# A change to a kernel

A Trainium2 kernel in raw Bass. Each change is traced through the code before it is run; then its result is given, and at the end why.

## The inputs

From the reference program:

~~~python
kernel_name = 'mk_decoder_postln_d1_seqx_r4_15b2f5'
~~~

The reference program's inputs, by name, type and shape:

~~~text
x: float32 [16, 256, 256]
ctx_1024: float32 [16, 120, 256]
L0_attn_attention_mask: int32 [4, 1024]
L0_attn_Wq: float32 [256, 256]
L0_attn_bq: float32 [256]
L0_attn_Wqa: float32 [256, 256]
L0_attn_bqa: float32 [256]
L0_attn_Wk: float32 [256, 256]
L0_attn_bk: float32 [256]
L0_attn_Wka: float32 [256, 256]
L0_attn_bka: float32 [256]
L0_attn_Wv: float32 [256, 256]
L0_attn_bv: float32 [256]
L0_attn_gamma: float32 [256]
L0_attn_beta: float32 [256]
L0_xattn_w_sim: float32 [768]
L0_xattn_b_sim: float32 [1]
L0_xattn_W_qv: float32 [1024, 256]
L0_xattn_b_qv: float32 [256]
L0_ffn_ln1_g: float32 [256]
L0_ffn_ln1_b: float32 [256]
L0_ffn_ln2_g: float32 [256]
L0_ffn_ln2_b: float32 [256]
L0_ffn_Wq: float32 [256, 256]
L0_ffn_bq: float32 [256]
L0_ffn_Wk: float32 [256, 256]
L0_ffn_bk: float32 [256]
L0_ffn_Wv: float32 [256, 256]
L0_ffn_bv: float32 [256]
L0_ffn_Wo: float32 [256, 256]
L0_ffn_bo: float32 [256]
L0_ffn_Wr: float32 [256, 8]
L0_ffn_br: float32 [8]
L0_ffn_e_w1: float32 [8, 256, 1024]
L0_ffn_e_b1: float32 [8, 1024]
L0_ffn_e_w2: float32 [8, 1024, 256]
L0_ffn_e_b2: float32 [8, 256]
~~~

## The kernel

This version passes the check below. Parts that the changes do not touch are left out, as marked.

~~~python
from contextlib import ExitStack
import concourse.bass as bass
from concourse import mybir
F32 = mybir.dt.float32
F32R = mybir.dt.float32r
I32 = mybir.dt.int32
BF16 = mybir.dt.bfloat16
ALU = mybir.AluOpType
ACT = mybir.ActivationFunctionType
AX = mybir.AxisListType
P = 128
B, S, D = 16, 256, 256
T = B * S
NT = T // P
TB = 4
BLK = TB * P
NBLK = T // BLK
# ... lines 18 to 21 left out
E, F = 8, 1024
FT = F // P
EPS = 1e-5
TE = 256
PAD = TE
CAP = T
# ... lines 28 to 30 left out
MATS = ["Wq", "Wk", "Wv", "Wqa", "Wka", "Wf0", "Wf1", "Wf2", "Wf3", "fWq", "fWk", "fWv", "fWo"]
N_GATED = 5
class Count:
    def __init__(self, sem, per):
        self.sem, self.per = sem, per
    def at(self, it, k=None):
        return it * self.per + (self.per if k is None else k)
# ... lines 38 to 44 left out
def decoder_kernel(nc, x, ctx_in, mats_in, cols_in, rows_in, wr_in, ident_in, tri_in, mask_in, lower_in,
                   slots_in, ids_in, unused_in, zeros_in, w1_in, w2_in, eb1_in, eb2_in, out):
    with ExitStack() as stack:
        def sb(name, shape, dt=F32):
            return stack.enter_context(nc.sbuf_tensor(name, shape, dt))
        def signal(name, per=1):
            return Count(stack.enter_context(nc.semaphore(name)), per)
        ps = stack.enter_context(nc.psum_tensor("ps", [P, 8, 512], F32))
        def pair(bank):
            return ps[:, bank:bank + 2, :].rearrange("p b (t d) -> p (b t) d", t=2)
        def wait_apart(eng, *waits):
            waits = [(sem, value if isinstance(value, int) else eng.to_reg(value)) for sem, value in waits]
# ... lines 57 to 59 left out
        def scatter(pool, js, sem):
            for j in js:
                pool.indirect_dma_start(lists, bass.IndirectOffsetOnAxis(dst[:, j:j + 1], 0), pairs[:, j, :], None).then_inc(sem, 16)
        def tile_of(bank, t):
            return ps[:, bank + t // 2, (t % 2) * D:(t % 2 + 1) * D]
        h_rows = nc.dram_tensor("h_rows", (T + PAD, D), F32, kind="Internal").ap()
        r_rows = nc.dram_tensor("r_rows", (T + PAD, D), F32, kind="Internal").ap()
        lists = nc.dram_tensor("lists", (E * CAP + SPARE, 2), I32, kind="Internal").ap()
        cols = sb("cols_sb", [P, len(COLS), KC])
        ident = sb("ident_sb", [P, P])
        raw = sb("raw_weights", [P, KC * F + FT * D])
# ... lines 71 to 77 stand in the diff
        eps_t = sb("eps_half", [P, TB])
        def load_expert(sp, e):
            sp.dma_start(raw[:, 0:KC * F].rearrange("p (k f) -> p k f", k=KC),
# ... lines 81 to 86 stand in the diff
            def fsig(name, per=1):
                return Count(front.enter_context(nc.semaphore(name)), per)
            mats = fb("mats_sb", [P, len(MATS), KC, D])
            rows = fb("rows_sb", [P, sum(ROWS.values())])
            wr = fb("wr_sb", [P, KC, E])
# ... lines 92 to 98 stand in the diff
            W = {n: mats[:, i] for i, n in enumerate(MATS)}
            col = {n: (lambda kc, i=i: cols[:, i, kc:kc + 1]) for i, n in enumerate(COLS)}
# ... lines 101 to 111 left out
            hT = fb("hT", [P, KC, BLK])
            qT = fb("qT", [P, KC, BLK])
            kT = fb("kT", [P, KC, BLK])
# ... lines 115 to 121 left out
            x1T = fb("x1T", [P, KC, BLK])
# ... lines 123 to 126 left out
            chT = fb("cross_hT", [P, KC, BLK])
# ... lines 128 to 132 left out
            AT = fb("AT", [C, BLK])
# ... lines 134 to 144 left out
            qz = fb("q_even_odd", [P, 2, KC, BLK])
            skT = fb("self_kT", [P, KC, BLK])
# ... lines 147 to 156 left out
            oT = fb("oT", [P, KC, BLK])
            at_ = fb("a_tok", [P, TB, D])
# ... lines 159 to 165 stand in the diff
            rsm = fb("router_sum", [P, TB])
# ... lines 167 to 173 stand in the diff
            ids = fb("ids_sb", [P, TB])
            rm = fb("router_mask", [P, TB, E], BF16)
# ... lines 176 to 278 left out
            rl_nm = fsig("rl_nm")
            rl_exp = fsig("rl_exp", TB)
# ... lines 281 to 292 stand in the diff
            pos_sb = fsig("pos_sb", 2)
            slot_a = fsig("slot_a")
# ... lines 295 to 297 left out
            scattered = fsig("scattered", 16 * TB * E)
            lists_free = fsig("lists_free")
# ... lines 300 to 306 stand in the diff
                free = SLOTS - 8
                if slot < free:
                    return CROSS + (62 - CROSS) * (slot + 1) // free - 1
                return Y_END - 1 if slot == SLOTS - 1 else min(62 + slot - free, Y_END - 2)
            def blocks(eng, attention, project, route, gated, cross):
                def one_pass(it, has_attention=True, has_behind=True, has_gated=True, has_cross=True):
# ... lines 313 to 315 left out
                    steps = [n for n in range(X_END) if (has_behind if n < GATED or n >= ROUTE else has_gated)]
# ... lines 317 to 322 left out
                eng.wait_ge(rest_loaded.sem, 16 * NREST)
# ... lines 324 to 326 left out
                with eng.Fori(1, NBLK - 2) as it:
                    one_pass(it)
                one_pass(NBLK - 2, has_gated=False)
                one_pass(NBLK - 1, has_gated=False, has_cross=False)
                one_pass(NBLK, has_attention=False, has_gated=False, has_cross=False)
# ... lines 332 to 334 left out
            def stats(eng, norm, b, n, src):
                per = norm.out.per
                for t in range(TB):
                    eng.bn_stats(norm.parts[:, t, :], src[:, t, :]).then_inc(norm.stat_done.sem, 1)
                for t in range(TB):
                    wait_apart(eng, (norm.stat_done.sem, b * per + n * TB + t + 1))
                    eng.bn_aggr(norm.mv[:, t, :], norm.parts[:, t, :]).then_inc(norm.mv_done.sem, 1)
                eng.wait_ge(norm.mv_done.sem, b * per + n * TB + TB)
                eng.tensor_scalar(norm.ve[:, :], norm.mv[:, :, 1], EPS, None, ALU.add).then_inc(norm.ve_done.sem, 1)
            def normalize(eng, norm, b, n, src, dst):
                eng.wait_ge(norm.rstd_done.sem, norm.rstd_done.at(b, n + 1))
                for t in range(TB):
                    eng.tensor_scalar(dst[:, t, :], src[:, t, :], norm.mv[:, t, 0:1], norm.rstd[:, t:t + 1],
                                      ALU.subtract, ALU.mult).then_inc(norm.out.sem, 1)
# ... lines 349 to 359 left out
            def evacuate(eng, it, g):
                eng.wait_ge(pT_ps.sem, pT_ps.at(it, g + 1))
# ... lines 362 to 368 stand in the diff
                sp.dma_start(xt[:, :, :], x[0:TB].rearrange("t p d -> p t d")).then_inc(x_in.sem, 16)
                sp.dma_start(ident[:, :], ident_in).then_inc(c_loaded.sem, 16)
                sp.dma_start(slots[:, :, :], slots_in).then_inc(c_loaded.sem, 16)
                for i in range(len(MATS)):
                    if i == N_GATED:
                        sp.dma_start(tri[:, :, :], tri_in).then_inc(c_loaded.sem, 16)
                        sp.dma_start(rows[:, :], rows_in).then_inc(c_loaded.sem, 16)
                    sp.dma_start(mats[:, i], mats_in[i].rearrange("(k p) n -> p k n", p=P))\
                        .then_inc((c_loaded if i < N_GATED else rest_loaded).sem, 16)
# ... lines 378 to 384 stand in the diff
                sp.dma_start(h_rows[T:T + PAD, :], zeros_in).then_inc(lists_set.sem, 16)
                sp.dma_start(r_rows[T:T + PAD, :], zeros_in).then_inc(lists_set.sem, 16)
                sp.dma_start(ctx[:, :, :], ctx_in[0:SB].rearrange("b c d -> c b d")).then_inc(ctx_in_.sem, 16)
                def load_x(b):
                    sp.wait_ge(a_sum.sem, a_sum.at(b - 1))
                    sp.dma_start(xt[:, :, :], x[bass.ds(b * TB, TB)].rearrange("t p d -> p t d")).then_inc(x_in.sem, 16)
                def load_context(b):
                    sp.wait_ge(hq_ps.sem, hq_ps.at(b - 1))
                    sp.dma_start(ctx[:, :, :], ctx_in[bass.ds(b * SB, SB)].rearrange("b c d -> c b d")).then_inc(ctx_in_.sem, 16)
                def store_h(b):
# ... lines 395 to 402 stand in the diff
                    load_context(b)
# ... lines 404 to 415 stand in the diff
                sp.wait_ge(lists_set.sem, 48)
                sp.wait_ge(h_out.sem, 16 * NBLK)
                sp.wait_ge(r_out.sem, 16 * NBLK)
            @block.gpsimd
            def _(pool):
# ... lines 421 to 435 left out
                def keep(b):
                    pool.wait_ge(lnc.out.sem, lnc.out.at(b, TB))
                    if not (isinstance(b, int) and b == 0):
                        pool.wait_ge(acc_xa.sem, acc_xa.at(b - 1))
                    pool.tensor_tensor(xb[:, :, :], x2[:, :, :], over_tiles(row["bo"]), ALU.add).then_inc(kept.sem, 1)
                    pool.tensor_copy(xr[:, :, :], x2[:, :, :]).then_inc(kept.sem, 1)
                def project(b):
                    yield 3
# ... lines 444 to 449 stand in the diff
                        keep(b + 1)
                def route(b):
                    yield ROUTE
                    if isinstance(b, int) and b == NBLK - 3:
# ... lines 454 to 456 left out
                    if isinstance(b, int) and b < NBLK - 1:
                        enlist(b)
                        free(b)
                def gated(b, has_behind):
                    if isinstance(b, int) and b == 2:
# ... lines 462 to 470 left out
                    pool.tensor_tensor(hn[:, :, :], lg[:, :, :], xt[:, :, :], ALU.add).then_inc(a_sum.sem, 1)
# ... lines 472 to 475 left out
                def cross(b):
# ... lines 477 to 480 left out
                    pool.tensor_tensor(x1b[:, :, :], x1[:, :, :], over_tiles(row["bqv"]), ALU.add).then_inc(x1b_sb.sem, 1)
# ... lines 482 to 487 left out
            def _(act):
# ... lines 489 to 515 left out
                def cross(b):
                    yield 40
                    act.wait_ge(cT_ps.sem, cT_ps.at(b))
                    act.activation(cT[:, :, :], ps[:, Y, 0:KC * SB * C].rearrange("p (k c) -> p k c", k=KC), ACT.Copy).then_inc(cT_sb.sem, 1)
                    act.wait_ge(x1T_ps.sem, x1T_ps.at(b, 1))
                    act.activation(x1T[:, 0, :], ps[:, Y + 1, :], ACT.Copy).then_inc(x1T_sb.sem, 1)
                    yield 42
                    act.wait_ge(x1T_ps.sem, x1T_ps.at(b))
                    act.activation(x1T[:, 1, :], ps[:, Y, :], ACT.Copy).then_inc(x1T_sb.sem, 1)
# ... lines 525 to 531 left out
                    act.activation(AT[:, :], ps[0:C, Y, :], ACT.Copy).then_inc(AT_sb.sem, 1)
# ... lines 533 to 536 left out
                    for mc in range(KC):
                        act.wait_ge(hq_ps.sem, hq_ps.at(b, mc + 1))
                        act.activation(hqT[:, mc, :], ps[:, Y + mc, :], ACT.Copy).then_inc(hqT_sb.sem, 1)
# ... lines 540 to 549 left out
                def attention(it):
                    for g in range(G + 2):
# ... lines 552 to 563 left out
                        if 1 <= g <= G and by_act(g - 1):
                            evacuate(act, it, g - 1)
                            act.activation(PT[:, (g - 1) % 3, :], ps[:, 2, :], ACT.Copy).then_inc(pT1_sb.sem, 1)
                        yield
                def project(b):
                    yield 1
                    for kc in range(KC):
                        act.wait_ge(oT_ps.sem, oT_ps.at(b, kc + 1))
                        act.activation(oT[:, kc, :], ps[:, X + kc, :], ACT.Copy).then_inc(oT_sb.sem, 1)
                def route(b):
                    yield 31
                    scaled(b, h2T_ps, X, h2T, "g2", "b2", h2T_sb)
                    yield 34
# ... lines 577 to 585 stand in the diff
                dve.wait_ge(c_loaded.sem, 16 * NLOAD)
                dve.memset(taken[:, :], 0.0).then_inc(consts.sem, 1)
                dve.tensor_copy(dst[:, :], slots[:, 0, :]).then_inc(listed.sem, 2)
                dve.memset(pairs[:, :, :], 0).then_inc(listed.sem, 2)
                dve.tensor_copy(identb[:, :], ident[:, :]).then_inc(consts.sem, 1)
                for eo, n in enumerate(("even", "odd")):
                    i = COLS.index(n)
                    dve.tensor_scalar(qscale[:, eo, :], cols[:, i, :], HD ** -0.5, None, ALU.mult).then_inc(consts.sem, 1)
                dve.wait_ge(consts.sem, 4)
                for eo in range(2):
                    for kc in range(KC):
                        dve.tensor_tensor(qbias[:, eo, kc:kc + 1], qscale[:, eo, kc:kc + 1], col["fbq"](kc), ALU.mult).then_inc(consts.sem, 1)
                def feature_logits(b, n, bias):
                    for t in range(TB):
                        if t % 2 == 0:
                            wait_apart(dve, (lg_ps.sem, lg_ps.at(b, n * HV + t // 2 + 1)))
                        dve.tensor_tensor_reduce(lg[:, t, :], tile_of(X, t), row[bias], 1.0, -3.0e38, ALU.add, ALU.max,
                                                 mx[:, t:t + 1]).then_inc(lg_sb.sem, 1)
                    dve.wait_ge(lg_sb.sem, lg_sb.at(b, n * TB + TB))
                    dve.tensor_scalar(nm[:, :], mx[:, :], -(D ** -0.5), None, ALU.mult).then_inc(lg_nm.sem, 1)
                def feature_weight(b, n):
# ... lines 607 to 609 left out
                    for t in range(TB):
                        if t % 2 == 0:
                            dve.wait_ge(tok_ps.sem, tok_ps.at(b, n * HV + t // 2 + 1))
                        dve.scalar_tensor_tensor(wt[:, t, :], pt[:, t, :], rs[:, t:t + 1], tile_of(X, t),
                                                 ALU.mult, ALU.mult).then_inc(w_sb.sem, 1)
                def half(bank, i):
                    return ps[:, bank + i, :].rearrange("p (t d) -> p t d", t=2), slice(2 * i, 2 * i + 2)
                def values(b, ready, bank, dst, bias, done):
                    for i in range(HV):
                        dve.wait_ge(ready.sem, ready.at(b, i + 1))
                        v, ts = half(bank, i)
                        dve.tensor_tensor(dst[:, ts, :], v, over_tiles(row[bias], 2), ALU.add).then_inc(done.sem, 1)
                def gated(b, has_behind):
# ... lines 623 to 634 left out
                    for mc in range(KC):
                        dve.wait_ge(pool_ps.sem, pool_ps.at(b, mc + 1))
                        dve.wait_ge(kT_sb.sem, kT_sb.at(b, mc + 1))
                        dve.tensor_tensor(hT[:, mc, :], ps[:, X + mc, :], kT[:, mc, :], ALU.mult).then_inc(mT_sb.sem, 1)
# ... lines 639 to 643 left out
                    for i in range(HV):
                        dve.wait_ge(pk_ps.sem, pk_ps.at(b, i + 1))
                        m, ts = half(X, i)
                        dve.tensor_tensor(lg[:, ts, :], m, vt[:, ts, :], ALU.mult).then_inc(a_mul.sem, 1)
# ... lines 648 to 655 left out
                def cross(b):
                    yield 43
                    for kc in range(KC):
                        dve.wait_ge(x1T_sb.sem, x1T_sb.at(b, kc + 1))
                        dve.tensor_scalar(chT[:, kc, :], x1T[:, kc, :], col["w3"](kc), col["w2"](kc), ALU.mult, ALU.add).then_inc(xwT_sb.sem, 1)
# ... lines 661 to 663 left out
                    dve.tensor_reduce(cmx[:, :], sim[:, :, 0:C], AX.X, ALU.max).then_inc(sim_mx.sem, 1)
                    dve.wait_ge(sim_mx.sem, sim_mx.at(b))
                    dve.tensor_scalar(cnm[:, :], cmx[:, :], -1.0, None, ALU.mult).then_inc(sim_nm.sem, 1)
                    dve.scalar_tensor_tensor(bm[:, :], cmx[:, :], row["bs"], sim[:, :, C], ALU.add, ALU.add).then_inc(sim_nm.sem, 1)
# ... lines 668 to 671 left out
                    for t in range(TB):
                        dve.tensor_scalar(cw[:, t, :], cp[:, t, :], crs[:, t:t + 1], None, ALU.mult).then_inc(A_sb.sem, 1)
                    dve.wait_ge(mrow_ps.sem, mrow_ps.at(b))
                    dve.tensor_reduce(bg[:, :], ps[0:1, Y + 1, :].rearrange("p (b s) -> p b s", b=SB), AX.X, ALU.max).then_inc(g_sb.sem, 1)
# ... lines 676 to 682 left out
                    dve.tensor_tensor(xhT[:, :, :], hqT[:, :, :], x1T[:, :, :], ALU.mult).then_inc(xhT_sb.sem, 1)
# ... lines 684 to 687 left out
                    for i in range(SB):
                        dve.tensor_scalar(hc[:, i, :], ps[:, Y + 1, 3 * i:3 * i + KC], hcr[:, i:i + 1], None, ALU.mult).then_inc(hc_sb.sem, 1)
                    dve.wait_ge(hc_sb.sem, hc_sb.at(b))
                    for i in range(SB):
                        for kc in range(KC):
                            dve.scalar_tensor_tensor(Wx[:, i, kc, :], W["Wf3"][:, kc, :], hc[:, i, kc:kc + 1], W["Wf0"][:, kc, :],
                                                     ALU.mult, ALU.add).then_inc(Wx_sb.sem, 1)
                    yield 55
                    dve.wait_ge(x1b_sb.sem, x1b_sb.at(b))
                    for i in range(HV):
                        dve.wait_ge(hcq_ps.sem, hcq_ps.at(b, i + 1))
                        v, ts = half(Y, i)
                        dve.tensor_tensor(chn[:, ts, :], v, x1b[:, ts, :], ALU.add).then_inc(b_sum.sem, 1)
# ... lines 701 to 715 left out
                def attention(it):
                    for g in range(G + 2):
                        if g < G:
                            t, heads, nb = PORTIONS[g]
                            dve.wait_ge(s_ps.sem, s_ps.at(it, g + 1))
                            dve.tensor_reduce(mx4[:, g % 2, 0:len(heads)], ps[:, g % 2, :].rearrange("p (h k) -> p h k", h=len(heads)),
                                              AX.X, ALU.max).then_inc(s_mx.sem, 1)
                            dve.wait_ge(s_mx.sem, s_mx.at(it, g + 1))
                            dve.tensor_scalar(nm4[:, g % 2, 0:len(heads)], mx4[:, g % 2, 0:len(heads)], -1.0, None, ALU.mult).then_inc(s_nm.sem, 1)
# ... lines 725 to 729 left out
                        for t in range(TB):
# ... lines 731 to 738 left out
                            dve.tensor_tensor(ot[:, t, :].rearrange("p (h d) -> p h d", h=H), o,
                                              rs16[:, :].rearrange("p (h o) -> p h o", o=1).to_broadcast([P, H, HD]),
                                              ALU.mult).then_inc(o_sb.sem, 1)
                        yield
                def project(b):
                    yield 3
                    dve.wait_ge(kept.sem, kept.at(b))
                    for i in range(HV):
                        dve.wait_ge(ao_ps.sem, ao_ps.at(b, i + 1))
                        v, ts = half(X, i)
                        dve.tensor_tensor(at_[:, ts, :], v, xb[:, ts, :], ALU.add).then_inc(c_sum.sem, 1)
# ... lines 750 to 755 left out
                def route(b):
                    yield 33
                    dve.wait_ge(rl_ps.sem, rl_ps.at(b))
                    dve.tensor_tensor(rl[:, :, :], ps[:, X, 0:TB * E].rearrange("p (t e) -> p t e", t=TB), over_tiles(row["br"]), ALU.add).then_inc(rl_sb.sem, 1)
# ... lines 760 to 763 left out
                    dve.tensor_scalar(rnm[:, :], rt8[:, :, 0], -1.0, None, ALU.mult).then_inc(rl_nm.sem, 1)
# ... lines 765 to 768 left out
                    for t in range(TB):
                        dve.scalar_tensor_tensor(rw[:, t, :], rl[:, t, :], rt8[:, t, 1:2], rex[:, t, :], ALU.is_ge, ALU.mult,
# ... lines 771 to 774 left out
                    dve.tensor_tensor(rw[:, :, :], rw[:, :, :], rrs[:, :].rearrange("p (t o) -> p t o", o=1).to_broadcast([P, TB, E]),
                                      ALU.mult).then_inc(rl_out.sem, 1)
                    yield 36
                    dve.wait_ge(pos_ps.sem, pos_ps.at(b))
                    pos = ps[:, X, 0:TB * E]
                    dve.tensor_tensor(d1[:, :].rearrange("p (t e) -> p t e", t=TB), pos.rearrange("p (t e) -> p t e", t=TB),
                                      over_tiles(taken[:, :]), ALU.add).then_inc(pos_sb.sem, 1)
                    dve.wait_ge(pos_sb.sem, pos_sb.at(b, 1))
                    dve.tensor_tensor(taken[:, :], ps[:, X, TB * E:TB * E + E], taken[:, :], ALU.add).then_inc(pos_sb.sem, 1)
                    dve.tensor_tensor(d2[:, :], d1[:, :], slots[:, 1, :], ALU.add).then_inc(slot_a.sem, 1)
                    dve.wait_ge(slot_a.sem, slot_a.at(b))
                    dve.tensor_tensor(d3[:, :], d2[:, :], rm[:, :, :].rearrange("p t e -> p (t e)"), ALU.mult).then_inc(slot_b.sem, 1)
# ... lines 787 to 803 stand in the diff
                dve.wait_ge(counted.sem, 1)
                dve.tensor_scalar(ci[:, 1, :], ci[:, 0, :], TE.bit_length() - 1, None, ALU.logical_shift_right).then_inc(counted.sem, 1)
# ... lines 806 to 808 left out
                for e in range(1, E):
                    dve.wait_ge(counted.sem, 3 + e)
                    dve.tensor_tensor(cf[:, 1, e:e + 1], cf[:, 1, e - 1:e], cf[:, 0, e - 1:e], ALU.add).then_inc(counted.sem, 1)
# ... lines 812 to 814 left out
            def _(pe):
# ... lines 816 to 818 left out
                def to_features(src, bank, done, kcs=range(KC)):
                    for kc in kcs:
                        for t in range(TB):
                            ins = pe.transpose(ps[:, bank + kc, t * P:(t + 1) * P], src[:, t, kc * P:(kc + 1) * P], ident[:, :])
                        ins.then_inc(done.sem, 1)
                def to_tokens(b, src, done, free, n):
                    for i in range(HV):
                        pe.wait_ge(free.sem, free.at(b, n * TB + 2 * i + 2))
                        for t in (2 * i, 2 * i + 1):
                            for kc in range(KC):
                                ins = pe.transpose(tile_of(X, t)[:, kc * P:(kc + 1) * P], src[:, kc, t * P:(t + 1) * P], ident[:, :])
                        ins.then_inc(done.sem, 1)
                def weight_rows(b, w, src, bank, done, free=None):
                    for mc in range(KC):
                        if free:
                            pe.wait_ge(free.sem, free.at(b, free.per // KC * (mc + 1)))
# ... lines 835 to 965 left out
                def attention(it):
# ... lines 967 to 982 left out
                    def turn(g):
# ... lines 984 to 986 left out
                        for i in range(4):
                            ins = pe.transpose(ps[:, 2, i * P:(i + 1) * P], p2[:, g % 2, i * P:(i + 1) * P], ident[:, :])
# ... lines 989 to 1012 left out
                def project(b):
                    yield 0
# ... lines 1015 to 1021 stand in the diff
                    token_rows(b, lambda t: [(oT, W["fWo"])], X, ao_ps)
                def route(b):
                    yield 30
                    pe.wait_ge(ln2.out.sem, ln2.out.at(b))
                    if not (isinstance(b, int) and b + 3 >= NBLK):
                        pe.wait_ge(a_mul.sem, a_mul.at(b + 3))
                    to_features(h2n, X, h2T_ps)
                    yield 32
                    pe.wait_ge(h2T_sb.sem, h2T_sb.at(b))
                    for t in range(TB):
                        for kc in range(KC):
                            ins = pe.matmul(ps[:, X, t * E:(t + 1) * E], h2T[:, kc, t * P:(t + 1) * P], wr[:, kc, :], start=(kc == 0), stop=(kc == KC - 1))
# ... lines 1034 to 1036 left out
                    for t in range(TB):
                        o = ps[:, X, t * E:(t + 1) * E]
                        for u in range(t):
                            pe.matmul(o, onesb[:, :], rm[:, u, :], start=(u == 0), stop=False)
                        pe.matmul(o, lower[:, :], rm[:, t, :], start=(t == 0), stop=True)
# ... lines 1042 to 1058 stand in the diff
                return back.enter_context(nc.sbuf_tensor(name, shape, dt))
            def bsig(name, per=1):
                return Count(back.enter_context(nc.semaphore(name)), per)
            RING = 4
            NW = 8
            WC = (KC * F + FT * D) // NW
# ... lines 1065 to 1070 stand in the diff
            hT = bb("h_T", [P, KC, TE])
            hh = bb("h_hi", [P, KC, TE], F32R)
            hl = bb("h_lo", [P, KC, TE], F32R)
            mid = bb("mid", [P, RING, TE])
            midh = bb("mid_hi", [P, RING, TE], F32R)
            midl = bb("mid_lo", [P, RING, TE], F32R)
            y = bb("y", [P, 2, D])
            OB = 4
            rt = bb("r_tok", [P, OB, TB, D])
            ost = bb("out_st", [P, 2, TB, 6])
            omv = bb("out_mv", [P, 2, TB, 2])
            ove = bb("out_ve", [P, 2, TB])
# ... lines 1083 to 1088 stand in the diff
            hg_in = bsig("hg_in", 32)
            T_ps = bsig("T_ps")
            hT_sb = bsig("hT_sb_e", KC)
            h_hi = bsig("h_hi_set")
            h_lo = bsig("h_lo_set")
            up_ps = bsig("up_ps", FT)
            mid_sb = bsig("mid_sb", FT)
            mid_hi = bsig("mid_hi_set", FT)
            mid_lo = bsig("mid_lo_set", FT)
            mid_used = bsig("mid_used", FT)
            y_sb = bsig("y_sb", 2)
            lis_in = bsig("lis_in", 16)
            sc_done = bsig("sc_done", 32)
            r_in = [bsig(f"r_in_{j}", 16) for j in range(OB)]
            o_st = bsig("o_st", TB)
            o_mv = bsig("o_mv", TB)
            o_ve = bsig("o_ve")
            o_rstd = bsig("o_rstd")
            o_out = bsig("o_out", TB)
            stored = [bsig(f"stored_{j}", 16) for j in range(OB)]
            all_scattered = bsig("all_scattered")
            enlisted_0 = bsig("enlisted_0", 16 * TB)
            enlisted = bsig("enlisted", 16 * TB * (E - 1))
            may_load = bsig("may_load")
# ... lines 1113 to 1115 left out
            def w2_of(w, j):
                return w[:, j, KC * F:].rearrange("p (f d) -> p f d", f=FT)
# ... lines 1118 to 1125 left out
            def tiles_of(eng, e):
                mine = eng.value_load(tiles[0:1, 0, bass.ds(e, 1)], min_val=2, max_val=CAP // TE)
                before = eng.value_load(tiles[0:1, 1, bass.ds(e, 1)], min_val=0, max_val=E * CAP // TE)
# ... lines 1129 to 1132 left out
            def _(sp):
                sp.dma_start(lis[:, :, :], unused_in[0:TE, :].rearrange("(h p) c -> p h c", p=P)).then_inc(lis_in.sem, 16)
                sp.wait_ge(lis_in.sem, 16)
                sp.dma_start(lis[:, :, :], unused_in[0:TE, :].rearrange("(h p) c -> p h c", p=P)).then_inc(lis_in.sem, 16)
# ... lines 1137 to 1140 left out
                def expert(e, j, last):
                    mine, before = tiles_of(sp, e)
# ... lines 1143 to 1150 left out
                with sp.Fori(0, NBLK // OB) as i:
                    for j in range(OB):
                        sp.wait_ge(stored[j].sem, stored[j].at(i))
                        sp.dma_start(rt[:, j], r_rows[bass.ds((i * OB + j) * BLK, BLK), :].rearrange("(t p) d -> p t d", p=P)).then_inc(r_in[j].sem, 16)
                for j in range(OB):
                    sp.wait_ge(stored[j].sem, 16 * NBLK // OB + 16)
            @block.gpsimd
            def _(pool):
                pool.memset(y[:, :, :], 0.0).then_inc(y_sb.sem, 2 * y_sb.per)
                pool.nop().then_inc(T_ps.sem, 1)
                scatter(pool, range(0, TB * E, E), enlisted_0.sem)
                pool.wait_ge(enlisted_0.sem, enlisted_0.per)
                pool.nop().then_inc(may_load.sem, 2)
                pool.wait_ge(y_sb.sem, 2 * y_sb.per)
                pool.wait_ge(lis_in.sem, 2 * 16)
                for h in range(2):
                    pool.indirect_dma_start(r_rows, bass.IndirectOffsetOnAxis(lis[:, h, 0:1], 0), y[:, h, :], None,
                                            compute_op=ALU.add).then_inc(sc_done.sem, 16)
                def load_rows(n):
                    wait_apart(pool, (li_in.sem, li_in.at(n)))
                    for h in range(2):
                        pool.indirect_dma_start(hg[:, h, :], None, h_rows, bass.IndirectOffsetOnAxis(li[:, h, 0:1], 0)).then_inc(hg_in.sem, 16)
                def add_rows(n):
                    wait_apart(pool, (y_sb.sem, y_sb.at(n)), (lis_in.sem, lis_in.at(n)), (sc_done.sem, sc_done.at(n)))
                    for h in range(2):
                        pool.indirect_dma_start(r_rows, bass.IndirectOffsetOnAxis(lis[:, h, 0:1], 0), y[:, h, :], None,
                                                compute_op=ALU.add).then_inc(sc_done.sem, 16)
                def expert(e, j, last):
                    mine, before = tiles_of(pool, e)
                    def tile(k):
                        add_rows(before + k)
                        load_rows(before + k + 1)
                    if isinstance(e, int) and e == 0:
# ... lines 1184 to 1186 left out
                        pool.wait_ge(enlisted.sem, enlisted.per)
# ... lines 1188 to 1193 left out
                    if last:
                        end = before + mine
# ... lines 1196 to 1203 left out
                with pool.Fori(0, NBLK // 2) as i:
                    for j in range(2):
                        pool.wait_ge(o_ve.sem, o_ve.at(i * 2 + j))
                        pool.tensor_tensor(ors[:, j, :], ove[:, j, :], eps_t[:, :], ALU.pow).then_inc(o_rstd.sem, 1)
            @block.scalar
# ... lines 1209 to 1214 stand in the diff
                    for kc in range(KC):
                        act.activation(hT[:, kc, :], ps[:, 4, kc * TE:(kc + 1) * TE], ACT.Identity, bias=cols[:, COLS.index("b2"), kc:kc + 1],
                                       scale=cols[:, COLS.index("g2"), kc:kc + 1]).then_inc(hT_sb.sem, 1)
                act.wait_ge(w_in.sem, w_in.at(0))
# ... lines 1219 to 1221 left out
                def tile(e, k, n, j, split=None):
                    for f in range(FT):
                        act.wait_ge(up_ps.sem, up_ps.at(n, f + 1))
                        act.wait_ge(mid_lo.sem, mid_lo.at(n, f + 1))
                        act.activation(mid[:, f % RING, :], ps[:, f % RING, 0:TE], ACT.Gelu, bias=b1e[:, j, f:f + 1]).then_inc(mid_sb.sem, 1)
                        if split:
                            split(f)
                    h_out_of_psum(n + 1)
                    act.wait_ge(sc_done.sem, sc_done.at(n + 2))
                    act.dma_start(lis[:, :, :], list_part(e, k)).then_inc(lis_in.sem, 16)
                def expert(e, j, last):
                    mine, before = tiles_of(act, e)
                    act.activation(b1e[:, j, :], eb1[:, bass.ds(e, 1), :].rearrange("p o f -> p (o f)"), ACT.Copy).then_inc(b1_set.sem, 1)
                    act.wait_ge(b1_set.sem, b1_set.at(e))
                    if last:
                        tile(e, 0, before, j)
# ... lines 1238 to 1243 stand in the diff
                            load_expert(act, e + 2)
                    with act.Fori(1, mine) as k:
                        tile(e, k, before + k, j)
# ... lines 1247 to 1249 left out
                with act.Fori(0, NBLK // OB) as i:
                    for j in range(OB):
                        act.wait_ge(o_out.sem, o_out.at(i * OB + j))
                        act.dma_start(out[bass.ds((i * OB + j) * TB, TB)].rearrange("t p d -> p t d"), ob[:, j]).then_inc(stored[j].sem, 16)
            @block.vector
            def _(dve):
                dve.nop().then_inc(mid_lo.sem, RING)
                def split_lo(e, j, c):
                    dve.wait_ge(w_split_hi.sem, w_split_hi.at(e, c + 1))
                    w = slice(c * WC, (c + 1) * WC)
                    dve.tensor_tensor(wlo[:, j, w], raw[:, w], whi[:, j, w].bitcast(F32), ALU.subtract).then_inc(w_split_lo.sem, 1)
# ... lines 1261 to 1263 left out
                    dve.wait_ge(h_hi.sem, h_hi.at(n))
                    dve.tensor_tensor(hl[:, :, :], hT[:, :, :], hh[:, :, :].bitcast(F32), ALU.subtract).then_inc(h_lo.sem, 1)
# ... lines 1266 to 1272 stand in the diff
                        dve.tensor_copy(midh[:, f % RING, :], mid[:, f % RING, :]).then_inc(mid_hi.sem, 1)
                        dve.wait_ge(mid_hi.sem, mid_hi.at(n, f + 1))
                        dve.tensor_tensor(midl[:, f % RING, :], mid[:, f % RING, :], midh[:, f % RING, :].bitcast(F32),
                                          ALU.subtract).then_inc(mid_lo.sem, 1)
                        if split and f:
                            split(f - 1)
# ... lines 1279 to 1294 stand in the diff
                        k = i * OB + j
                        dve.wait_ge(r_in[j].sem, r_in[j].at(i))
# ... lines 1297 to 1302 left out
                        dve.tensor_scalar(ove[:, j % 2, :], omv[:, j % 2, :, 1], EPS, None, ALU.add).then_inc(o_ve.sem, 1)
                    def out_rows(j):
# ... lines 1305 to 1307 left out
                        for t in range(TB):
                            dve.tensor_scalar(ob[:, j, t, :], rt[:, j, t, :], omv[:, j % 2, t, 0:1], ors[:, j % 2, t:t + 1],
                                              ALU.subtract, ALU.mult).then_inc(o_out.sem, 1)
# ... lines 1311 to 1316 left out
            def _(pe):
                pe.nop().then_inc(mid_used.sem, RING)
                def turn(n):
                    pe.wait_ge(hg_in.sem, hg_in.at(n))
                    for h in range(2):
                        for kc in range(KC):
                            ins = pe.transpose(ps[:, 4, kc * TE + h * P:kc * TE + (h + 1) * P], hg[:, h, kc * P:(kc + 1) * P], ident[:, :])
                    ins.then_inc(T_ps.sem, 1)
                turn(0)
                def tile(n, j):
                    def up(f):
                        pe.wait_ge(mid_sb.sem, mid_sb.at(n, f + 1))
                        fs = slice(f * P, (f + 1) * P)
                        terms = ((w1_of(whi, j), hh), (w1_of(wlo, j), hh), (w1_of(whi, j), hl))
                        for i, (w, h) in enumerate(terms):
                            for kc in range(KC):
                                ins = pe.matmul(ps[:, f % RING, 0:TE], w[:, kc, fs], h[:, kc, :],
                                                start=(i == 0 and kc == 0), stop=(i == 2 and kc == KC - 1))
                        ins.then_inc(up_ps.sem, 1)
                    def down(f):
                        pe.wait_ge(mid_lo.sem, mid_lo.at(n, f + 1) + RING)
                        if f == 0:
                            pe.wait_ge(y_sb.sem, y_sb.at(n))
                        for h in range(2):
                            hs = slice(h * P, (h + 1) * P)
                            terms = ((midh, w2_of(whi, j)), (midh, w2_of(wlo, j)), (midl, w2_of(whi, j)))
                            for i, (m, w) in enumerate(terms):
                                ins = pe.matmul(ps[:, 5, h * D:(h + 1) * D], m[:, f % RING, hs], w[:, f, :],
                                                start=(f == 0 and i == 0 and h == 0), stop=(f == FT - 1 and i == 2),
                                                skip_group_check=True)
                        ins.then_inc(mid_used.sem, 1)
                    pe.wait_ge(h_lo.sem, h_lo.at(n))
                    LEAD = 3
                    for f in range(LEAD):
                        up(f)
                    for f in range(FT):
                        if f + LEAD < FT:
                            up(f + LEAD)
                        if f + LEAD == FT - 1:
                            turn(n + 1)
                        down(f)
                def expert(e, j, last):
                    mine, before = tiles_of(pe, e)
# ... lines 1360 to 1363 left out
def kernel(**inputs):
# ... lines 1365 to 1370 left out
    a, xa, ff = "L0_attn_", "L0_xattn_", "L0_ffn_"
    halves = np.arange(D) // HD % 2
    w_sim = g[xa + "w_sim"]
    vec = {
        "bq": g[a + "bq"], "bk": g[a + "bk"], "gamma": g[a + "gamma"], "beta": g[a + "beta"],
        "w1": w_sim[:D], "w2": w_sim[D:2 * D], "w3": w_sim[2 * D:],
        "g1": g[ff + "ln1_g"], "b1": g[ff + "ln1_b"], "g2": g[ff + "ln2_g"], "b2": g[ff + "ln2_b"],
        "fbq": g[ff + "bq"], "fbk": g[ff + "bk"],
        "even": (halves == 0).astype(f32), "odd": (halves == 1).astype(f32),
    }
    cols = np.stack([vec[n].reshape(KC, P) for n in COLS]).transpose(2, 0, 1)
    rvec = {"bv": g[a + "bv"], "bqa": g[a + "bqa"], "bka": g[a + "bka"], "bqv": g[xa + "b_qv"],
            "fbv": g[ff + "bv"], "bo": g[ff + "bo"], "br": g[ff + "br"], "bs": g[xa + "b_sim"]}
    rows = np.broadcast_to(np.concatenate([rvec[n] for n in ROWS]), (P, sum(ROWS.values())))
    Wf = g[xa + "W_qv"]
    mat = {"Wq": g[a + "Wq"], "Wqa": g[a + "Wqa"], "Wk": g[a + "Wk"], "Wka": g[a + "Wka"], "Wv": g[a + "Wv"],
           "fWq": g[ff + "Wq"], "fWk": g[ff + "Wk"], "fWv": g[ff + "Wv"], "fWo": g[ff + "Wo"]}
    for i in range(4):
        mat[f"Wf{i}"] = Wf[i * D:(i + 1) * D]
    mats = np.stack([mat[n] for n in MATS])
    ident = np.eye(P, dtype=f32)
    t = np.arange(P)
    le = t[:, None] <= t[None, :]
    tri = np.stack([le / (t + 1.0), np.ones((P, P)) / (t + P + 1.0), le / (t + P + 1.0)], 1).astype(f32)
    mask = np.where(t[None, :] > t[:, None], -1e30, 0.0).astype(np.dtype(mb.dt.np(mb.dt.bfloat16)))[:, None, :]
    spare = E * CAP + (np.arange(TB * E)[None, :] * P + t[:, None]).astype(f32)
    start = np.tile(np.arange(E) * CAP, TB)[None, :].astype(f32)
    unused = np.zeros((E * CAP, 2), np.int32)
    unused[:, 0] = T + np.arange(E * CAP) % PAD
    arrays = {
        "x": g["x"].reshape(NT, P, D), "ctx": g["ctx_1024"], "mats": mats, "cols": cols, "rows": rows,
        "wr": g[ff + "Wr"], "ident": ident, "tri": tri, "mask": mask,
# ... lines 1403 to 1409 stand in the diff
    args = [nc.dram_tensor(k, v.shape, mb.dt.from_np(v.dtype), kind="ExternalInput").ap() for k, v in arrays.items()]
    args.append(nc.dram_tensor("out", (NT, P, D), F32, kind="ExternalOutput").ap())
    decoder_kernel(nc, *args)
    r = run(nc, [arrays], core_ids=[0])
    return r.results[0]["out"].reshape(B, S, D)
~~~

## The check

Each version is built for the chip and then run in the instruction-level simulator with its race detector on. The run must end, and the outputs must be finite and agree with the reference within bounds. A version can fail by a data race, a semaphore race, a deadlock, NaN or inf, wrong values, a read of memory that it has not written, or a refusal by the build. The simulator fills memory that was never written with NaN and refuses most reads of bytes that still belong to an earlier tile. The race detector takes semaphore waits and drains, with what follows from them, as order. Queue order serves between TensorE's matmuls and transposes, except in the row-tile case below; on another engine it does not order a compute instruction's write after an earlier compute instruction's read, whatever the distance. It also counts as data races, when nothing orders them, two engines on one PSUM bank and 32-partition quadrant, reads included; two matmuls from different row tiles of one tiling mode into one bank and quadrant; and two Pool instructions in which different Q7 cores both read or both write the same 16 partitions, the cores being counted from each operand's start partition. A wait on an engine's compute instruction covers its earlier compute instructions. Most reads of SBUF or PSUM bytes last written under another tensor's name are refused, padding included.

## Change 1, to the kernel above

~~~diff
--- before.py
+++ after.py
@@ -71,7 +71,8 @@
         tiles = sb("tiles", [1, 2, E], I32)
         dst = sb("slot", [P, TB * E], I32)
         pairs = sb("pairs", [P, TB * E, 2], I32)
-        w_in = signal("w_in", 32)
+        raw_b2 = sb("raw_b2", [P, D])
+        w_in = signal("w_in", 48)
         eb1 = sb("expert_b1", [P, E, FT])
         c_loaded = signal("consts_loaded", 16)
         rest_loaded = signal("rest_loaded", 16)
@@ -81,6 +82,7 @@
                          w1_in[bass.ds(e, 1)].rearrange("o (k p) f -> p (o k) f", p=P)).then_inc(w_in.sem, 16)
             sp.dma_start(raw[:, KC * F:].rearrange("p (f d) -> p f d", f=FT),
                          w2_in[bass.ds(e, 1)].rearrange("o (f p) d -> p (o f) d", p=P)).then_inc(w_in.sem, 16)
+            sp.dma_start(raw_b2[:, :], eb2_in[bass.ds(e, 1)].rearrange("o p d -> p (o d)")).then_inc(w_in.sem, 16)
         with ExitStack() as front:
             def fb(name, shape, dt=F32):
                 return front.enter_context(nc.sbuf_tensor(name, shape, dt))
@@ -92,7 +94,6 @@
             identb = fb("identb", [P, P], BF16)
             tri = fb("tri_sb", [P, 3, P])
             mask = fb("mask_sb", [P, 1, P], BF16)
-            eb2 = fb("expert_b2", [E, D])
             ones = fb("ones", [P, P])
             qscale = fb("qscale", [P, 2, KC])
             qbias = fb("qbias", [P, 2, KC])
@@ -159,7 +160,6 @@
             h2n = fb("h2n_tok", [P, TB, D])
             h2T = fb("h2T", [P, KC, BLK])
             xa = fb("x2_plus_a", [P, TB, D])
-            rt_ = fb("r_tok_f", [P, TB, D])
             rl = fb("router_logits", [P, TB, E])
             rt8 = fb("router_sorted", [P, TB, 8])
             rnm = fb("router_negmax", [P, TB])
@@ -167,7 +167,6 @@
             rrs = fb("router_rsum", [P, TB])
             rex = fb("router_exp", [P, TB, E])
             rw = fb("router_w", [P, TB, E])
-            wT = fb("router_wT", [E, BLK])
             lower = fb("lower_sb", [P, P], BF16)
             onesb = fb("ones_bf16", [P, P], BF16)
             slots = fb("slots_sb", [P, 2, TB * E])
@@ -281,12 +280,8 @@
             rl_w = fsig("rl_w", TB)
             rl_rs = fsig("rl_rs")
             rl_out = fsig("rl_out")
-            wT_ps = fsig("wT_ps")
-            wT_sb = fsig("wT_sb")
-            mb_ps = fsig("mb_ps")
             acc_xa = fsig("acc_xa")
             h_out = fsig("h_out", 16)
-            r_sb = fsig("r_sb")
             r_out = fsig("r_out", 16)
             rm_sb = fsig("rm_sb", TB)
             pos_ps = fsig("pos_ps")
@@ -300,7 +295,7 @@
             counted = fsig("counted")
             block = front.enter_context(nc.Block())
             X, Y = 4, 6
-            GATED, ROUTE, X_END = 5, 30, 40
+            GATED, ROUTE, X_END = 5, 30, 37
             CROSS, Y_END = 39, 67
             SLOTS = 3 * (G + 2)
             def cross_step(slot):
@@ -362,7 +357,7 @@
                 if g >= 3:
                     eng.wait_ge(pT_used.sem, pT_used.at(it, g - 2))
             NLOAD = 5 + N_GATED
-            NREST = 6 + len(MATS) - N_GATED
+            NREST = 5 + len(MATS) - N_GATED
             @block.sync
             def _(sp):
                 sp.dma_start(cols[:, :, :], cols_in).then_inc(c_loaded.sem, 16)
@@ -378,7 +373,6 @@
                 sp.dma_start(mask[:, :, :], mask_in).then_inc(rest_loaded.sem, 16)
                 sp.dma_start(wr[:, :, :], wr_in.rearrange("(k p) n -> p k n", p=P)).then_inc(rest_loaded.sem, 16)
                 sp.dma_start(eb1[:, :, :], eb1_in).then_inc(rest_loaded.sem, 16)
-                sp.dma_start(eb2[:, :], eb2_in).then_inc(rest_loaded.sem, 16)
                 sp.dma_start(lower[:, :], lower_in).then_inc(rest_loaded.sem, 16)
                 sp.dma_start(ids[:, :], ids_in).then_inc(rest_loaded.sem, 16)
                 sp.dma_start(lists[0:E * CAP, :], unused_in).then_inc(lists_set.sem, 16)
@@ -395,8 +389,8 @@
                     sp.wait_ge(ln2.out.sem, ln2.out.at(b))
                     sp.dma_start(h_rows[bass.ds(b * BLK, BLK), :].rearrange("(t p) d -> p t d", p=P), h2n[:, :, :]).then_inc(h_out.sem, 16)
                 def store_r(b):
-                    sp.wait_ge(r_sb.sem, r_sb.at(b))
-                    sp.dma_start(r_rows[bass.ds(b * BLK, BLK), :].rearrange("(t p) d -> p t d", p=P), rt_[:, :, :]).then_inc(r_out.sem, 16)
+                    sp.wait_ge(acc_xa.sem, acc_xa.at(b))
+                    sp.dma_start(r_rows[bass.ds(b * BLK, BLK), :].rearrange("(t p) d -> p t d", p=P), xa[:, :, :]).then_inc(r_out.sem, 16)
                 load_x(1)
                 load_expert(sp, 0)
                 for b in range(1, 3):
@@ -404,12 +398,12 @@
                     load_x(b + 1)
                 with sp.Fori(1, NBLK - 3) as it:
                     store_h(it - 1)
+                    store_r(it - 1)
                     load_context(it + 2)
                     load_x(it + 3)
-                    store_r(it - 1)
                 store_h(NBLK - 4)
+                store_r(NBLK - 4)
                 load_context(NBLK - 1)
-                store_r(NBLK - 4)
                 for b in range(NBLK - 3, NBLK):
                     store_h(b)
                     store_r(b)
@@ -444,6 +438,8 @@
                     root(ln2, b, 0)
                     yield 4
                     pool.wait_ge(kept.sem, kept.at(b))
+                    if not (isinstance(b, int) and b == 0):
+                        pool.wait_ge(r_out.sem, r_out.at(b - 1))
                     pool.tensor_tensor(xa[:, :, :], at_[:, :, :], xr[:, :, :], ALU.add).then_inc(acc_xa.sem, 1)
                     final = isinstance(b, int) and b == NBLK - 1
                     if not final:
@@ -577,9 +573,6 @@
                     act.wait_ge(rl_nm.sem, rl_nm.at(b))
                     for t in range(TB):
                         act.activation(rex[:, t, :], rl[:, t, :], ACT.Exp, bias=rnm[:, t:t + 1]).then_inc(rl_exp.sem, 1)
-                    yield 37
-                    act.wait_ge(wT_ps.sem, wT_ps.at(b))
-                    act.activation(wT[:, :], ps[0:E, X + 1, :], ACT.Copy).then_inc(wT_sb.sem, 1)
                 blocks(act, attention, project, route, gated, cross)
             @block.vector
             def _(dve):
@@ -787,17 +780,12 @@
                     dve.wait_ge(slot_b.sem, slot_b.at(b))
                     dve.wait_ge(lists_free.sem, lists_free.at(b))
                     dve.tensor_tensor(dst[:, :], d3[:, :], slots[:, 0, :], ALU.add).then_inc(listed.sem, 1)
+                    dve.wait_ge(rl_out.sem, rl_out.at(b))
                     dve.tensor_copy(pairs[:, :, 1].bitcast(F32), rw[:, :, :].rearrange("p t e -> p (t e)")).then_inc(listed.sem, 1)
                     dve.tensor_copy(pairs[:, :, 0].rearrange("p (t e) -> p t e", t=TB),
                                     ids[:, :].rearrange("p (t o) -> p t o", o=1).to_broadcast([P, TB, E])).then_inc(listed.sem, 1)
                     dve.wait_ge(listed.sem, listed.at(b + 1, 3))
                     dve.tensor_scalar(ids[:, :], ids[:, :], float(BLK), None, ALU.add).then_inc(listed.sem, 1)
-                    yield 39
-                    dve.wait_ge(mb_ps.sem, mb_ps.at(b))
-                    dve.wait_ge(acc_xa.sem, acc_xa.at(b))
-                    if not (isinstance(b, int) and b == 0):
-                        dve.wait_ge(r_out.sem, r_out.at(b - 1))
-                    dve.tensor_tensor(rt_[:, :, :], pair(X), xa[:, :, :], ALU.add).then_inc(r_sb.sem, 1)
                 blocks(dve, attention, project, route, gated, cross)
                 dve.wait_ge(pos_sb.sem, pos_sb.at(NBLK - 1))
                 dve.tensor_scalar(ci[:, 0, :], taken[0:1, :], float(TE - 1), None, ALU.add).then_inc(counted.sem, 1)
@@ -1015,7 +1003,7 @@
                     pe.wait_ge(o_sb.sem, o_sb.at(b))
                     if not (isinstance(b, int) and b + 2 >= NBLK):
                         pe.wait_ge(a_mul.sem, a_mul.at(b + 2))
-                    pe.wait_ge(r_sb.sem, r_sb.at(b - 1))
+                    pe.wait_ge(pos_sb.sem, pos_sb.at(b - 1))
                     to_features(ot, X, oT_ps)
                     yield 2
                     pe.wait_ge(oT_sb.sem, oT_sb.at(b))
@@ -1042,17 +1030,6 @@
                     for t in range(TB):
                         ins = pe.matmul(ps[:, X, TB * E:TB * E + E], onesb[:, :], rm[:, t, :], start=(t == 0), stop=(t == TB - 1))
                     ins.then_inc(pos_ps.sem, 1)
-                    yield 36
-                    pe.wait_ge(rl_out.sem, rl_out.at(b))
-                    for t in range(TB):
-                        ins = pe.transpose(ps[0:E, X + 1, t * P:(t + 1) * P], rw[:, t, :], ident[:, :])
-                    ins.then_inc(wT_ps.sem, 1)
-                    yield 38
-                    pe.wait_ge(wT_sb.sem, wT_sb.at(b))
-                    pe.wait_ge(pos_sb.sem, pos_sb.at(b))
-                    for t in range(TB):
-                        ins = pe.matmul(tile_of(X, t), wT[:, t * P:(t + 1) * P], eb2[:, :], start=True, stop=True)
-                    ins.then_inc(mb_ps.sem, 1)
                 blocks(pe, attention, project, route, gated, cross)
         with ExitStack() as back:
             def bb(name, shape, dt=F32):
@@ -1065,6 +1042,8 @@
             whi = bb("w_hi", [P, 2, KC * F + FT * D], F32R)
             wlo = bb("w_lo", [P, 2, KC * F + FT * D], F32R)
             b1e = bb("b1_of_expert", [P, 2, FT])
+            b2e = bb("b2_of_expert", [P, 2, D])
+            b2w = bb("b2_weighted", [P, 2, D])
             li = bb("list_in", [P, 2, 2], I32)
             lis = bb("list_out", [P, 2, 2], I32)
             hg = bb("h_gathered", [P, 2, D])
@@ -1083,6 +1062,8 @@
             ors = bb("out_rstd", [P, 2, TB])
             ob = bb("out_buf", [P, OB, TB, D])
             w_split_hi = bsig("w_split_hi", NW)
+            b2_set = bsig("b2_set")
+            b2w_set = bsig("b2w_set", 2)
             w_split_lo = bsig("w_split_lo", NW)
             b1_set = bsig("b1_set")
             li_in = bsig("li_in", 16)
@@ -1209,6 +1190,8 @@
             def _(act):
                 act.nop().then_inc(mid_sb.sem, RING)
                 def split_hi(e, j, c):
+                    if c == 0:
+                        act.activation(b2e[:, j, :], raw_b2[:, :], ACT.Copy).then_inc(b2_set.sem, 1)
                     act.activation(whi[:, j, c * WC:(c + 1) * WC], raw[:, c * WC:(c + 1) * WC], ACT.Copy).then_inc(w_split_hi.sem, 1)
                 def h_out_of_psum(n):
                     act.wait_ge(T_ps.sem, T_ps.at(n) + 1)
@@ -1238,6 +1221,7 @@
                     else:
                         act.wait_ge(w_in.sem, w_in.at(e + 1))
                         act.wait_ge(mid_used.sem, before * FT + RING)
+                        act.wait_ge(b2w_set.sem, before * b2w_set.per)
                         tile(e, 0, before, j, lambda c: split_hi(e + 1, 1 - j, c))
                         if not isinstance(e, int):
                             act.wait_ge(w_split_lo.sem, w_split_lo.at(e + 1))
@@ -1266,7 +1250,7 @@
                 for c in range(NW):
                     split_lo(0, 0, c)
                 split_h(0)
-                def tile(n, split=None):
+                def tile(e, n, j, split=None):
                     for f in range(FT):
                         dve.wait_ge(mid_sb.sem, mid_sb.at(n, f + 1) + RING)
                         dve.wait_ge(mid_used.sem, mid_used.at(n, f + 1))
@@ -1279,16 +1263,20 @@
                     split_h(n + 1)
                     if split:
                         split(FT - 1)
-                    dve.wait_ge(mid_used.sem, mid_used.at(n) + RING)
+                    dve.wait_ge(b2_set.sem, b2_set.at(e))
                     dve.wait_ge(lis_in.sem, lis_in.at(n + 2))
                     for h in range(2):
-                        dve.tensor_scalar(y[:, h, :], ps[:, 5, h * D:(h + 1) * D], lis[:, h, 1:2].bitcast(F32), None,
-                                          ALU.mult).then_inc(y_sb.sem, 1)
+                        dve.tensor_scalar(b2w[:, h, :], b2e[:, j, :], lis[:, h, 1:2].bitcast(F32), None, ALU.mult).then_inc(b2w_set.sem, 1)
+                    dve.wait_ge(b2w_set.sem, b2w_set.at(n))
+                    dve.wait_ge(mid_used.sem, mid_used.at(n) + RING)
+                    for h in range(2):
+                        dve.scalar_tensor_tensor(y[:, h, :], ps[:, 5, h * D:(h + 1) * D], lis[:, h, 1:2].bitcast(F32), b2w[:, h, :],
+                                                 ALU.mult, ALU.add).then_inc(y_sb.sem, 1)
                 def expert(e, j, last):
                     mine, before = tiles_of(dve, e)
-                    tile(before, None if last else lambda c: split_lo(e + 1, 1 - j, c))
+                    tile(e, before, j, None if last else lambda c: split_lo(e + 1, 1 - j, c))
                     with dve.Fori(1, mine) as k:
-                        tile(before + k)
+                        tile(e, before + k, j)
                 experts(dve, expert)
                 with dve.Fori(0, NBLK // OB) as i:
                     def out_stats(j):
@@ -1403,7 +1391,7 @@
         "lower": (t[:, None] < t[None, :]).astype(mask.dtype), "slots": np.stack([spare, start - spare], 1),
         "ids": (t[:, None] + P * np.arange(TB)[None, :]).astype(f32), "unused": unused, "zeros": np.zeros((PAD, D), f32),
         "w1": g[ff + "e_w1"], "w2": g[ff + "e_w2"],
-        "eb1": g[ff + "e_b1"].reshape(E, FT, P).transpose(2, 0, 1), "eb2": g[ff + "e_b2"],
+        "eb1": g[ff + "e_b1"].reshape(E, FT, P).transpose(2, 0, 1), "eb2": np.broadcast_to(g[ff + "e_b2"][:, None, :], (E, P, D)),
     }
     arrays = {k: np.ascontiguousarray(v) for k, v in arrays.items()}
     nc = bacc.Bacc("TRN2", target_bir_lowering=False, num_devices=1)
~~~

### Trace

1. Hunks in order.
   - `raw_b2 [P, D]` F32 is added in the outer stack. `w_in` goes from 32 to 48 per expert, and `load_expert` gains a third DMA.
   - `eb2`, `rt_`, `wT` and the semaphores `wT_ps`, `wT_sb`, `mb_ps`, `r_sb` go.
   - `X_END` goes from 40 to 37, and `NREST` from 6+8 to 5+8.
   - `store_r` reads `xa` after `acc_xa` and is issued earlier on SP. Pool waits `r_out` before writing `xa`.
   - ACT step 37, DVE step 39 and PE steps 36 and 38 go. DVE gains a `rl_out` wait, and PE's `project` waits `pos_sb` instead of `r_sb`.
   - The back part gains `b2e`, `b2w`, `b2_set` (1) and `b2w_set` (2). `split_hi` copies the bias, DVE's tail computes `b2w` then `y`, and ACT waits on `b2w_set`.
   - The host array `eb2` becomes (E, P, D).

2. Load counts. Remaining DMAs on `rest_loaded` are 8 matrices, mask, wr, eb1, lower and ids: 13 = 5 + 8. `load_expert` does three increments of 16, so after expert e the total is 48(e+1) = `w_in.at(e)`. Each next load follows a wait on the whole previous total in the printed path, so no partial count can stand in. `eb2_in[bass.ds(e, 1)]` as `p (o d)` is [128, 256], the shape of `raw_b2`.

3. Who orders reuse of `raw_b2`? ACT's copy to `b2e` stands before `w_split_hi` chunk 0 on ACT. DVE's `split_lo` waits `w_split_hi`, and ACT waits `w_split_lo.at(e + 1)` before `load_expert(act, e + 2)`. A wait on an engine's compute instruction covers its earlier compute instructions, so the copy is finished before the DMA overwrites. The startup reload lies in left-out lines, which reload `raw` too.

4. Front, `xa`. Pool writes `xa` for b after `r_out.at(b - 1)` = 16b; at b=0 inside the loop this is 0. SP's DMA for b waits `acc_xa.at(b)` = b+1. Read-after-write and overwrite are both closed. `at_` for the next block is written by DVE after `kept.at(b+1)`, and `keep` waits `acc_xa` first, so the lost DVE wait on `acc_xa` is not needed there.

5. Does moving `store_r` ahead of the loads make a cycle? In pass `it`, SP waits `ln2.out.at(it-1)` and `acc_xa.at(it-1)`, both from `project(it-1)` near steps 3 and 4. These need attention from an earlier pass and `r_out(it-2)`, issued one SP iteration earlier. `load_context(it+2)` and `load_x(it+3)` wait for work of the same pass and feed later ones. No cycle.

6. PSUM X under PE. `pe.wait_ge(pos_sb.sem, pos_sb.at(b - 1))` waits for 2b, both DVE operations of block b-1. The second reads `ps[:, X, TB * E:TB * E + E]`, the last route read of bank X. Bank X+1 now has only the h2T use in the route, whose evacuation PE waits for through `h2T_sb`. The transposes of `project(b)` therefore write free banks.

7. What did the removed chain through `mb_ps` and `r_sb` also order on DVE? `taken` written in block b-1 is read in block b: PE waits `pos_sb` 2b in `project(b)`, later issues `pos_ps(b)`, and DVE waits that. `d1`, `d2` and `d3` are each followed by a self-wait (`slot_a`, `slot_b`, `listed`). `rw` read by `pairs` is closed by the new `rl_out.at(b)`. Rewriting `rw` next block follows `listed.at(b+1, 3)`. The final `ids` add is followed, before the next block, by DVE waits on its own later instructions such as `s_mx`, which cover it. `rrs` rewriting is behind `rl_out`.

8. `X_END`. The highest printed step left is DVE's 36, so range(37) reaches it. The slot mapping and three Pool route lines are left out. With `has_gated=False` the steps number 5 + 7 = 12 instead of 15, moving step 36 later among the cross slots. Whether Pool's `enlist(b)` blocks before a cross step depends on unseen yields, so this stays a small open risk.

9. Back, `b2e`. `split_hi(0, 0, 0)` makes `b2_set` 1 = `at(0)`; the copy for e+1 goes to slot 1-j during `tile(e, 0)`. DVE in expert e waits e+1 and reads slot j. Overwriting slot 1-j requires expert e-1's readers done: ACT waits `before * 2`, and each tile adds 2 to `b2w_set`, so all `before` tiles have finished reading. At e=0 the value is 0.

10. Can that ACT wait hang? DVE's `b2w` for tile m = before-1 needs the `lis` DMA that ACT issued at the end of tile m. That DMA needs `sc_done.at(m + 2)` = 32(m+3), which is one dummy plus `add_rows(0)` to `add_rows(m+1)`. `add_rows(m+1)` needs `y_sb` 2m+4, i.e. the initial 4 plus tiles 0 to m-1. Nothing there needs ACT beyond tile m. `split_h(m+1)` comes from ACT's own tile m. It proceeds.

11. Is `b2w` overwritten while an earlier `y` operation reads it? DVE queue order would not do. In tile n+1, DVE waits `lis_in.at(n + 3)`. Its DMA follows `sc_done` 32(n+4), so `add_rows(n+2)`, which waited `y_sb` 2n+6 = 4 + 2(n+1), all of tile n. The read is complete. The same chain frees `y` and `lis`. Within a tile, `b2w_set.at(n)` = 2n+2 orders the read after both writes.

12. Bank 5. PE's first `down` of tile n+1 waits `mid_lo` from DVE's tile n+1, which stands after tile n's `y` on DVE. DVE waits `mid_used.at(n) + RING` just before reading. No two engines meet on the bank.

13. Operands. `scalar_tensor_tensor` takes one PSUM tensor and one SBUF tensor, which the Trainium skill's PSUM page allows (at most one tensor input from PSUM). The scalar is [P, 1] fp32. All start at partition 0.

14. Values. `y = ps * w + b2 * w`; summed over the two selected experts this equals the old router-weighted bias in `rt_`. Unused list entries have weight 0 and point at padding rows. `b2e` holds each expert's bias on all 128 partitions, because the host broadcasts it. `r_rows` starts from `xa` and accumulation begins in the later block, after SP's `r_out` wait for all blocks.

15. Space. The front loses 7 KiB and gains 1 KiB; the back gains 5 KiB over roughly 135 KiB. The back is not near the limit, and the front, which fitted before, only gets smaller.

16. Weighing. No printed line leaves a fault. The riskiest access is rewriting `b2w` in the next tile, closed by `dve.wait_ge(lis_in.sem, lis_in.at(n + 2))` through `sc_done` and `y_sb`. The remaining doubt is the slot remapping with its unseen Pool lines. The forecast is a pass.

Verdict before the run: it passes the check (chance of passing: 83 in 100).

### Result

The version passed the check.

## Why change 1 passed

A near version failed with a data race:

~~~text
RaceCondition: Single-core race (core 0)
WRITE(b2_of_expert) without proper synchronization with prior op READ(b2_of_expert) which is DVE instruction #1990, but this WRITE is only synchronized with DVE instructions through #1988.
Prior Instruction I-8246 : DVE TensorScalarPtr out=[dt.float32@b2_weighted_set+256:[[512, 128], [1, 256]]] in=[dt.float32@b2_of_expert_set:[[512, 128], [1, 256]], dt.float32@list_out_set+3:[[4, 128], [1, 1]]] op0=AluOpType.mult reverse0=False op1=AluOpType.bypass reverse1=False apply_transpose=False is_tensor_scalar_addr=False is_scalar_tensor_tensor=False is_tensor_tensor_scan=False negate_second_output=False  update:S[b2w_set]++1
[cut]
~~~

From that version to this one:

~~~diff
--- before.py
+++ after.py
@@ -1222,4 +1222,5 @@
                         act.wait_ge(w_in.sem, w_in.at(e + 1))
                         act.wait_ge(mid_used.sem, before * FT + RING)
+                        act.wait_ge(b2w_set.sem, before * b2w_set.per)
                         tile(e, 0, before, j, lambda c: split_hi(e + 1, 1 - j, c))
                         if not isinstance(e, int):
~~~

Most easily broken was reuse of `b2e`, which has two slots. During `tile(e, 0)`, ACT's `split_hi(e + 1, 1 - j, c)` overwrites slot `1 - j`, which DVE read in expert e-1 to form `b2w`. The protection is `act.wait_ge(b2w_set.sem, before * b2w_set.per)`: each tile adds 2, so `2 * before` means every earlier tile has read `b2e`.

The near version lacks only this line. Its message names a write of `b2_of_expert` against the DVE read that writes `b2_weighted_set+256` from `list_out_set+3`: the h = 1 multiply, reading slot 0. The write is not described in the printed part; the code's only writer after startup is ACT's copy in `split_hi`.

The remaining waits fall short. `mid_used` at `before * FT + RING` shows PE finished `down`, which waits on `mid_lo`, and DVE sets that before its tail. PE's `h_lo` wait, passed on through `up_ps`, reaches only `split_h`, likely #1988, just before the two `b2w` multiplies. ACT's `sc_done.at(n + 2)` at the end of the last earlier tile covers `y` only through the tile before that.

The rule is the checker's, shown by the message: an overwrite must be ordered by waits after the other engine's read.

On a chip. No chip run of this version is shown, and a pass in the simulator leaves that open.

The trace in hindsight. The forecast was right. Step 9 decided it: it found the slot reuse and quoted the wait that the near version lacks. Recount: `before * 2` matches two increments per tile, and 0 at e = 0. Step 10's counts hold (32(m+3); 2m+4 = 4 + 2m), as do step 11's (2n+6 = 4 + 2(n+1)). Step 16 ranked `b2w` as riskiest; the near run points to `b2e`, which step 9 had already closed. Step 8's slot remapping and step 3's startup reload rested on left-out lines; the pass settles both for the simulator.

To carry over. When a double-buffered operand gains a reader late in another engine's tile, check that the refill waits, directly or through other engines, on a semaphore raised by that reader itself or by a later compute instruction or drain of its engine; waits on the matmuls or on earlier instructions of the same engine do not by themselves cover it.
